# A change to a kernel

A Trainium2 kernel in raw Bass for eight cores. Each change is traced through the code before it is run; then its result is given, and at the end why.

## The inputs

From the reference program:

~~~python
kernel_name = 'mk_hybrid_d1_jaxref_1024_02ed6e'
~~~

The reference program's inputs, by name, type and shape, before any split over the cores:

~~~text
L0_attn_a_x: float32 [16, 2048, 1024]
L0_attn_a_Wq: float32 [1024, 1024]
L0_attn_a_bq: float32 [1024]
L0_attn_a_Wk: float32 [1024, 1024]
L0_attn_a_bk: float32 [1024]
L0_attn_a_Wv: float32 [1024, 1024]
L0_attn_a_bv: float32 [1024]
L0_attn_a_Wo: float32 [1024, 1024]
L0_attn_b_Wq: float32 [1024, 1024]
L0_attn_b_Wk: float32 [1024, 1024]
L0_attn_b_Wv: float32 [1024, 1024]
L0_attn_b_Wo: float32 [1024, 1024]
L0_attn_b_bo: float32 [1024]
L0_ffn_Wp1: float32 [1024, 128]
L0_ffn_bp1: float32 [128]
L0_ffn_Wp2: float32 [128, 8]
L0_ffn_bp2: float32 [8]
L0_ffn_W1: float32 [8, 1024, 2048]
L0_ffn_b1: float32 [8, 2048]
L0_ffn_W2: float32 [8, 2048, 1024]
L0_ffn_b2: float32 [8, 1024]
L0_ffn_Wo: float32 [1024, 1024]
L0_ffn_bo: float32 [1024]
~~~

## The kernel

This version passes the check below. Parts that the changes do not touch are left out, as marked.

~~~python
import numpy as np
from contextlib import ExitStack
import concourse.bass as bass
import concourse.mybir as mybir
from concourse.bass_utils import run_bass_kernel_spmd
from concourse.bass_core_rust import IndirectOffsetOnAxis
F32 = mybir.dt.float32
BF16 = mybir.dt.bfloat16
I32 = mybir.dt.int32
ALU = mybir.AluOpType
AX = mybir.AxisListType
AF = mybir.ActivationFunctionType
B, S, D = 16, 2048, 1024
H, HD = 16, 64
NSEQ = 2
NT = S // 128
NG = S // 512
NCH = D // 128
FF = 2048
NFC = FF // 128
NEXP, NAV = 8, 128
INV_SCALE_A = 1.0 / 32.0
SCALE_B = float(64 ** -0.25)
EPS_LN = 1e-5
EPS_B = 1e-6
TWO_PI_HI = float(np.float32(2 * np.pi))
TWO_PI_LO = float(2 * np.pi - np.float64(np.float32(2 * np.pi)))
KB = 1024
SEMS = (
# ... lines 30 to 44 left out
    "pmm",
    "pt1",
    "rope",
    "vmm",
    "vev",
    "qmm",
    "qev",
# ... lines 52 to 93 left out
class Table:
# ... lines 95 to 97 left out
        self.known = False
    def again(self):
        self.n = {}
        self.known = True
    def N(self, sem, key=None, by=1):
        self.n[sem] = self.n.get(sem, 0) + by
        if key is not None:
            self.at[sem, key] = self.n[sem]
        return by
    def V(self, sem, key):
        return self.at[sem, key] if self.known else self.at.get((sem, key), 1)
    def last(self, sem):
        return self.n[sem]
def emit(nc, T):
    N, V, last = T.N, T.V, T.last
    es = ExitStack()
    xin = nc.dram_tensor("xin", [NSEQ, S, D], F32, kind="ExternalInput")
    yout = nc.dram_tensor("yout", [NSEQ, S, D], F32, kind="ExternalOutput")
    xs = nc.dram_tensor("xs", [NSEQ, S, D], F32, kind="Internal")
    dr = {}
    for name, shape in [
        ("aWqT", [D, D]), ("aWkT", [D, D]), ("aWvT", [D, D]), ("aWoT", [D, D]),
        ("abq_fm", [128, NCH]), ("abk_fm", [128, NCH]), ("abv", [1, D]),
# ... lines 121 to 126 left out
    ]:
        dr[name] = nc.dram_tensor(name, shape, F32, kind="ExternalInput")
    sm = {name: es.enter_context(nc.semaphore(name)) for name in SEMS}
    place = [16512]
    def sb(name, shape, dt=F32):
        n = 4 if dt in (F32, I32) else 2
        for k in shape[1:]:
            n *= k
        t = nc.alloc_sbuf_tensor_at(name, shape, dt, offset=place[0])
        place[0] += (n + 31) // 32 * 32
        assert place[0] <= nc.sbuf_usable_end, name
        return t
    ident = sb("ident", [128, 128], BF16)
    psw = sb("psw", [128, 128], BF16)
    ones_b = sb("ones_b", [128, 64], BF16)
    one1 = sb("one1", [128, 1])
    mask2 = sb("mask2", [128, 2], BF16)
    rev8 = sb("rev8", [128, NEXP])
    grid = sb("grid", [128, NFC])
# ... lines 146 to 148 left out
    mv = sb("mv", [128, 8, 2])
    rn = sb("rn", [128, 8, 2])
    area = place[0]
    w_k, w_v, w_q, w_o = (sb(nm, [128, NCH, D], BF16) for nm in ("a_wk", "a_wv", "a_wq", "a_wo"))
    k_sb = sb("k_sb", [128, NCH, S], BF16)
    v_sb = sb("v_sb", [128, NT, D], BF16)
    ring5 = [sb(f"ring5_{i}", [128, NCH, 512], BF16) for i in range(5)]
    cos_t = sb("cos_t", [128, S], BF16)
    sin_t = sb("sin_t", [128, S], BF16)
    e_sb = sb("e_sb", [128, 4, 1024], BF16)
    pv_u = sb("pv_u", [128, 512])
    pv_s = sb("pv_s", [128, 512])
    raw = sb("raw", [128, 2, 512], BF16)
    rt1 = sb("rt1", [128, 2, 512], BF16)
    rt2 = sb("rt2", [128, 2, 512], BF16)
    a_xt = sb("a_xt", [128, 2, D])
    a_xn = sb("a_xn", [128, 1, D], BF16)
    bv_bc = sb("bv_bc", [128, D], BF16)
    bq_c = sb("bq_c", [128, NCH])
    bk_c = sb("bk_c", [128, NCH])
    place[0] = area + 64 * KB
    pos = sb("t_pos", [128, 512])
    ang = sb("t_ang", [128, 512])
    tq = sb("t_tq", [128, 512])
    tqi = sb("t_tqi", [128, 512], I32)
    tg1 = sb("t_g1", [128, 512])
    tsh = sb("t_sh", [128, 512])
    tcb = sb("t_cb", [128, 512])
    frow = sb("t_frow", [1, 128])
    fcol = sb("t_fcol", [128, 1])
    place[0] = area
    w1s = [sb(f"w1s{i}", [128, NCH, FF], BF16) for i in range(2)]
    w2s = sb("w2s", [128, NFC, D], BF16)
    wof = sb("wof", [128, NCH, D], BF16)
# ... lines 183 to 210 left out
    place[0] = area
# ... lines 212 to 230 left out
    wide = [es.enter_context(nc.psum_tensor(f"wide{i}", [128, 2, 512], F32)) for i in range(2)]
    bank = [es.enter_context(nc.psum_tensor(f"bank{i}", [128, 512], F32)) for i in range(4, 8)]
    half = [wide[0][:, 0, :], wide[0][:, 1, :], wide[1][:, 0, :], wide[1][:, 1, :]] + [b[:] for b in bank]
    def flip(i):
        return half[i].bitcast(BF16).rearrange("p (c t) -> p c t", c=NCH)
    def dsrc(n, s):
        return {"a": xin, "f": xs, "b": xs}[PH[n]][s]
    def ddst(n, s):
        return yout[s] if n == len(PH) - 1 else xs[s]
    def rows(ap, t):
        return ap[t * 128:(t + 1) * 128, :]
    PH = ("a", "f", "b", "f")
    def all_of(e, n):
        if n >= 0:
            e.wait_ge(sm["res"], V("res", (n, "end")))
    def pool_init(g):
        g.memset(ident[:], 0.0).then_inc(sm["const"], N("const"))
        g.memset(psw[:], 0.0).then_inc(sm["const"], N("const"))
        g.memset(mask2[:], 1.0).then_inc(sm["const"], N("const"))
        g.wait_ge(sm["const"], last("const"))
        g.affine_select(out=ident[:], in_=ident[:], compare_op=ALU.not_equal,
                        fill=1.0, base=0, pattern=[[-1, 128]], channel_multiplier=1)
        p3 = psw[:].rearrange("p (i two) -> p i two", two=2)
        g.affine_select(out=p3[:, :, 0], in_=p3[:, :, 0], compare_op=ALU.not_equal,
                        fill=-1.0, base=-1, pattern=[[-2, 64]], channel_multiplier=1)
        g.affine_select(out=p3[:, :, 1], in_=p3[:, :, 1], compare_op=ALU.not_equal,
                        fill=1.0, base=0, pattern=[[-2, 64]], channel_multiplier=1)
        g.affine_select(out=mask2[:, 0:1], in_=mask2[:, 0:1], compare_op=ALU.is_ge,
                        fill=0.0, base=63, pattern=[[0, 1]], channel_multiplier=-1)
        g.memset(ones_b[:], 1.0)
        g.memset(one1[:], 1.0)
        g.memset(mhalf[:], -0.5)
        g.memset(lnk[:], float(-np.log(SCALE_B)))
        g.iota(pos[:], pattern=[[1, 512]], base=0, channel_multiplier=0, allow_small_or_imprecise_dtypes=True)
        g.iota(rev8[:], pattern=[[-1, NEXP]], base=NEXP, channel_multiplier=0,
               allow_small_or_imprecise_dtypes=True)
        g.iota(grid[:], pattern=[[128, NFC]], base=0, channel_multiplier=1,
               allow_small_or_imprecise_dtypes=True)
        f3 = frow[:].rearrange("p (h i two) -> p h i two", h=2, two=2)
        for i in range(32):
            ins = g.memset(f3[:, :, i, :], float(np.float32(10000.0 ** (-i / 32.0))))
        ins.then_inc(sm["const"], N("const", "all"))
    def pool_rstd(g, n, k):
        g.wait_ge(sm["lns"], V("lns", (n, k)))
        g.tensor_scalar(rn[:, k % 8, 0:1], mv[:, k % 8, 1:2], EPS_LN, None, ALU.add).then_inc(sm["lnr"], N("lnr"))
        g.wait_ge(sm["lnr"], last("lnr"))
        g.tensor_tensor(rn[:, k % 8, 0:1], rn[:, k % 8, 0:1], mhalf[:, 0:1], ALU.pow).then_inc(sm["lnr"], N("lnr"))
        g.wait_ge(sm["lnr"], last("lnr"))
        g.tensor_scalar(rn[:, k % 8, 1:2], mv[:, k % 8, 0:1], rn[:, k % 8, 0:1], -1.0, ALU.mult, ALU.mult
                        ).then_inc(sm["lnr"], N("lnr", (n, k)))
    def load_w(g, n, nm, dst, src):
        for hf in range(2):
            g.dma_start(dst[:, hf * 4:hf * 4 + 4, :],
                        src.rearrange("(c p) j -> p c j", p=128)[:, hf * 4:hf * 4 + 4, :]
                        ).then_inc(sm[f"{nm}{hf}"], N(f"{nm}{hf}", n, 16))
    def pool_attn_a(g, n):
        load_w(g, n, "wk", w_k, dr["aWkT"])
        load_w(g, n, "wv", w_v, dr["aWvT"])
        g.dma_start(bv_bc[:], dr["abv"][0:1, :].partition_broadcast(128)).then_inc(sm["bv"], N("bv", n, 16))
        load_w(g, n, "wq", w_q, dr["aWqT"])
        load_w(g, n, "wo", w_o, dr["aWoT"])
        for s in range(NSEQ):
            k0 = s * 2 * NT
            for tt in range(4):
                pool_rstd(g, n, k0 + tt)
            for g_ in range(NG):
                for c in range(NCH):
                    pool_cos(g, "kev", (s, "k", g_, c), c, g_)
                if g_ + 1 < NG:
                    for tl in range(4):
                        pool_rstd(g, n, k0 + (g_ + 1) * 4 + tl)
            for c in range(NCH):
                pool_cos(g, "kev", (s, "q", 0, c), c, 0)
            for g_ in range(1, NG):
                for c in range(NCH):
                    pool_cos(g, "qev", (s, "q", g_, c), c, g_)
    def pool_cos(g, sem, key, c, g_):
        g.wait_ge(sm[sem], V(sem, key))
        prev = before_chunk(key, 2)
        if prev:
            g.wait_ge(sm["rope"], V("rope", prev))
        g.tensor_tensor(rt1[:, c % 2, :], raw[:, c % 2, :], cos_t[:, g_ * 512:(g_ + 1) * 512], ALU.mult
                        ).then_inc(sm["pt1"], N("pt1", key))
    CHUNKS = [(s, k, g_, c) for s in range(NSEQ) for k, g_ in
              [("k", 0), ("k", 1), ("k", 2), ("k", 3), ("q", 0), ("q", 1), ("q", 2), ("q", 3)]
              for c in range(NCH)]
    def before_chunk(key, by):
        i = CHUNKS.index(key) - by
        return CHUNKS[i] if i >= 0 else None
# ... lines 320 to 397 left out
    def load_x(sy, n, k, xt, nslot, s, t):
        sy.dma_start(xt[:, k % nslot, :], rows(dsrc(n, s), t)
                     ).then_inc(sm[f"ld{k % nslot}"], N(f"ld{k % nslot}", (n, k), 16))
    def store_x(sy, n, k, xt, nslot, s, t):
        i = stores[0] % 4
        if stores[0] >= 4:
            sy.wait_ge(sm[f"sd{i}"], last(f"sd{i}"))
        T.at["slot", (n, k)] = i
        sy.dma_start(rows(ddst(n, s), t), xt[:, k % nslot, :]
                     ).then_inc(sm[f"sd{i}"], N(f"sd{i}", (n, k), 16))
        stores[0] += 1
    def stored(sy, n, k):
        i = T.at["slot", (n, k)]
        sy.wait_ge(sm[f"sd{i}"], V(f"sd{i}", (n, k)))
    def all_stored(sy):
        for i in range(4):
            sy.wait_ge(sm[f"sd{i}"], last(f"sd{i}"))
    def sp_attn_a(sy, n):
        sy.dma_start(bq_c[:], dr["abq_fm"][:]).then_inc(sm["bq"], N("bq", n, 16))
        sy.dma_start(bk_c[:], dr["abk_fm"][:]).then_inc(sm["bk"], N("bk", n, 16))
        for s in range(NSEQ):
            k0 = s * 2 * NT
# ... lines 420 to 423 left out
                elif s > 0:
                    stored(sy, n, k - 2)
                load_x(sy, n, k, a_xt, 2, s, t)
            for t in range(NT):
                k = k0 + NT + t
                if t < 2:
                    sy.wait_ge(sm["lna"], V("lna", (n, k - 2)))
                else:
                    sy.wait_ge(sm["res"], V("res", (n, s, t - 2, 1)))
                    store_x(sy, n, k - 2, a_xt, 2, s, t - 2)
                    stored(sy, n, k - 2)
                load_x(sy, n, k, a_xt, 2, s, t)
            for t in range(NT - 2, NT):
                sy.wait_ge(sm["res"], V("res", (n, s, t, 1)))
                store_x(sy, n, k0 + NT + t, a_xt, 2, s, t)
    def sp_ffn(sy, n):
        all_of(sy, n - 1)
        all_stored(sy)
        for s in range(NSEQ):
            sy.dma_start(xl[:, s, :], dsrc(n, s)[S - 1:S, :].rearrange("o (c p) -> p (o c)", p=128),
                         allow_slow_non_contiguous=True).then_inc(sm["xl"], N("xl", (n, s), 16))
        sy.dma_start(wp1[:], dr["fWp1"].rearrange("(c p) f -> p c f", p=128)).then_inc(sm["rl0"], N("rl0", n, 16))
        sy.dma_start(bp1[:], dr["fbp1"][:]).then_inc(sm["rl1"], N("rl1", n, 16))
        sy.dma_start(wp2[:], dr["fWp2"][:]).then_inc(sm["rl2"], N("rl2", n, 16))
        sy.dma_start(bp2[:], dr["fbp2"][0:1, :].partition_broadcast(128)).then_inc(sm["rl3"], N("rl3", n, 16))
        sy.dma_start(bo_bc[:], dr["fbo"][0:1, :].partition_broadcast(128)).then_inc(sm["bo3"], N("bo3", n, 16))
        nk = NSEQ * NT
        for k in range(8):
# ... lines 452 to 481 left out
    def slot_x(s, g_):
        return ring5[(3 * s + g_) % 5]
    def slot_q(s, g_):
        return ring5[(3 * s + 4 + g_) % 5]
    def pe_a_flip(t, n, s, tt):
        k = s * 2 * NT + tt
        t.wait_ge(sm["lna"], V("lna", (n, k)))
        if tt > 1:
            t.wait_ge(sm["tra"], V("tra", (n, s, tt - 2)))
        pe_flip(t, a_xn[:, 0, :], 6 + tt % 2, "tr", (n, s, tt))
    def pe_chunk(t, n, s, kind, g_, c, w, wname):
        key = (s, kind, g_, c)
        prev = before_chunk(key, 2)
        if prev and prev[1:3] in (("k", 0), ("k", 1), ("k", 2), ("k", 3), ("q", 0)):
            t.wait_ge(sm["kev"], V("kev", prev))
        for cc in range(NCH):
            if c == 0 and cc % 4 == 0:
                t.wait_ge(sm[f"{wname}{cc // 4}"], V(f"{wname}{cc // 4}", n))
            ins = t.matmul(half[c % 2], w[:, cc, c * 128:(c + 1) * 128], slot_x(s, g_)[:, cc, :],
                           start=(cc == 0), stop=(cc == NCH - 1))
        ins.then_inc(sm["kmm"], N("kmm", key))
    def pe_swap(t, s, kind, g_, c):
        key = (s, kind, g_, c)
        t.wait_ge(sm["kev"], V("kev", key))
        prev = before_chunk(key, 2)
        if prev and prev[1:3] in (("k", 0), ("k", 1), ("k", 2), ("k", 3), ("q", 0)):
            t.wait_ge(sm["rope"], V("rope", (prev, "t2")))
        t.matmul(half[2 + c % 2], psw[:], raw[:, c % 2, :], start=True, stop=True
                 ).then_inc(sm["pmm"], N("pmm", key))
    def pe_attn_a(t, n, s):
        for tt in range(4):
            pe_a_flip(t, n, s, tt)
        for g_ in range(NG):
            t.wait_ge(sm["tra"], V("tra", (n, s, g_ * 4 + 3)))
            for c in range(NCH):
                pe_chunk(t, n, s, "k", g_, c, w_k, "wk")
                if c > 0:
                    pe_swap(t, s, "k", g_, c - 1)
            for u in range(8):
                tl, hf = u // 2, u % 2
                i = g_ * 8 + u
                if i > 1:
                    t.wait_ge(sm["vev"], V("vev", (s, i - 2)))
                for cc in range(NCH):
                    if u < 2 and g_ == 0 and cc % 4 == 0:
                        t.wait_ge(sm[f"wv{cc // 4}"], V(f"wv{cc // 4}", n))
                    ins = t.matmul(half[4 + u % 2], slot_x(s, g_)[:, cc, tl * 128:(tl + 1) * 128],
                                   w_v[:, cc, hf * 512:(hf + 1) * 512], start=(cc == 0), stop=(cc == NCH - 1))
                ins.then_inc(sm["vmm"], N("vmm", (s, i)))
                if u == 0:
                    pe_swap(t, s, "k", g_, NCH - 1)
                if g_ + 1 < NG and u in (4, 5, 6, 7):
                    pe_a_flip(t, n, s, (g_ + 1) * 4 + u - 4)
        for c in range(NCH):
            pe_chunk(t, n, s, "q", 0, c, w_q, "wq")
            if c > 0:
                pe_swap(t, s, "q", 0, c - 1)
        pe_swap(t, s, "q", 0, NCH - 1)
        t.wait_ge(sm["vev"], V("vev", (s, NG * 8 - 1)))
        t.wait_ge(sm["rope"], V("rope", (s, "q", 0, NCH - 1)))
        def place_of(i):
            return i // 128, i // 16 % 8, i % 16
        def scores(i):
            qg, hp, kc = place_of(i)
            if kc == 0 and qg > 0:
                t.wait_ge(sm["rope"], V("rope", (s, "q", qg, hp)))
            for hh in range(2):
                r = slice(hh * 64, hh * 64 + 64)
                ins = t.matmul(wide[i % 2][:, hh, :], k_sb[r, hp, kc * 128:(kc + 1) * 128],
                               slot_q(s, qg)[r, hp, :], start=True, stop=True)
            ins.then_inc(sm["st"], N("st", (s, i)))
        def values(i):
            qg, hp, kc = place_of(i)
            if kc == 0 and i > 0:
                t.wait_ge(sm["nev"], V("nev", (s, i // 16 - 1)))
            fl = dict(start=(kc == 0), stop=(kc == NT - 1), skip_group_check=True)
            for hh in range(2):
                r = slice(hh * 64, hh * 64 + 64)
                h0 = (2 * hp + hh) * 64
                t.matmul(half[4][r, :], v_sb[:, kc, h0:h0 + 64], e_sb[:, i % 4, hh * 512:(hh + 1) * 512],
                         tile_position=(0, hh * 64), **fl)
            for hh in range(2):
                r = slice(hh * 64, hh * 64 + 64)
                ins = t.matmul(half[5][r, :], ones_b[:], e_sb[:, i % 4, hh * 512:(hh + 1) * 512],
                               tile_position=(0, hh * 64), **fl)
            ins.then_inc(sm["pv"], N("pv", (s, i)))
        def out_mm(qg, u, cc, bk):
            tl, hf = u // 2, u % 2
            return t.matmul(half[bk], slot_q(s, qg)[:, cc, tl * 128:(tl + 1) * 128],
                            w_o[:, cc, hf * 512:(hf + 1) * 512], start=(cc == 0), stop=(cc == NCH - 1))
        def between(i):
            qg, r, kc = place_of(i)
            if kc < 8 and qg + 1 < NG:
                if kc == 0 and not (qg == 0 and r == 0):
                    t.wait_ge(sm["rope"], V("rope", (before_chunk((s, "q", qg + 1, r), 1), "t2")))
                ins = t.matmul(half[6], w_q[:, kc, r * 128:(r + 1) * 128], slot_x(s, qg + 1)[:, kc, :],
                               start=(kc == 0), stop=(kc == NCH - 1))
# ... lines 579 to 600 left out
        for i in range(n_st):
            t.wait_ge(sm["ex"], V("ex", (s, i)))
            if i + 2 < n_st:
                scores(i + 2)
            between(i)
            if i > 0:
                values(i - 1)
        values(n_st - 1)
        t.wait_ge(sm["nrm"], V("nrm", (s, NG * NCH - 1)))
        for u in range(8):
            if u > 0:
# ... lines 612 to 680 left out
    def pe_attn_b(t, n):
        all_of(t, n - 1)
        nj = NSEQ * NT
        C = [wide[1][:, 0, :].rearrange("p (c e) -> p c e", c=4), wide[1][:, 1, :].rearrange("p (c e) -> p c e", c=4)]
# ... lines 685 to 775 left out
                    ins.then_inc(sm["om"], N("om", (n, p, hf)))
    def pe_program(t):
        t.wait_ge(sm["const"], V("const", "all"))
        t.matmul(half[0][:, 0:1], frow[:], one1[0:1, :], start=True, stop=True).then_inc(sm["frq"], N("frq"))
        t.wait_ge(sm["tab"], V("tab", "fcol"))
        for s in range(NSEQ):
            pe_attn_a(t, 0, s)
        pe_ffn(t, 1)
        pe_attn_b(t, 2)
        pe_ffn(t, 3)
    def dve_init(v):
        def step(ins, key=None):
            ins.then_inc(sm["tab"], N("tab", key))
            v.wait_ge(sm["tab"], last("tab"))
        v.wait_ge(sm["const"], V("const", "all"))
        v.wait_ge(sm["frq"], last("frq") if T.known else 1)
        step(v.tensor_copy(fcol[:], half[0][:, 0:1]), "fcol")
        for b in range(NG):
            sl = slice(b * 512, (b + 1) * 512)
            step(v.tensor_scalar(ang[:], pos[:], float(b * 512), fcol[:], ALU.add, ALU.mult))
            step(v.tensor_scalar(tq[:], ang[:], float(1.0 / (2 * np.pi)), 0.5, ALU.mult, ALU.add))
            step(v.tensor_copy(tqi[:], tq[:]))
            step(v.tensor_copy(tq[:], tqi[:]))
            step(v.scalar_tensor_tensor(tcb[:], tq[:], -TWO_PI_HI, ang[:], ALU.mult, ALU.add))
            for lim, cmp, fix in ((np.pi, ALU.is_gt, ALU.add), (-np.pi, ALU.is_lt, ALU.subtract)):
                step(v.tensor_single_scalar(tg1[:], tcb[:], float(lim), cmp))
                step(v.tensor_tensor(tq[:], tq[:], tg1[:], fix))
            step(v.scalar_tensor_tensor(ang[:], tq[:], -TWO_PI_HI, ang[:], ALU.mult, ALU.add))
            step(v.tensor_scalar_mul(tq[:], tq[:], -TWO_PI_LO))
            step(v.tensor_add(ang[:], ang[:], tq[:]))
            v.tensor_scalar(ang[:], ang[:], float(np.pi), float(-np.pi), ALU.min, ALU.max
                            ).then_inc(sm["tab"], N("tab", (b, "ang")))
            v.wait_ge(sm["sin"], V("sin", (b, 1)))
            step(v.tensor_mul(tcb[:], tsh[:], tsh[:]))
            step(v.tensor_scalar(cos_t[:, sl], tcb[:], -2.0, 1.0, ALU.mult, ALU.add), (b, "end"))
    def dve_stats(v, n, k, xt, nslot):
        x = xt[:, k % nslot, :]
        v.wait_ge(sm[f"ld{k % nslot}"], V(f"ld{k % nslot}", (n, k)))
        for h2 in range(2):
            ins = v.bn_stats(st6[:, k % 8, h2, :], x[:, h2 * 512:(h2 + 1) * 512])
        ins.then_inc(sm["lns"], N("lns"))
        v.wait_ge(sm["lns"], last("lns"))
        v.bn_aggr(mv[:, k % 8, :], st6[:, k % 8, :, :]).then_inc(sm["lns"], N("lns", (n, k)))
    def dve_rotate(v, key, psem, bk, dst):
        s, kind, g_, c = key
        v.wait_ge(sm[psem], V(psem, key))
        v.tensor_tensor(rt2[:, c % 2, :], half[bk], sin_t[:, g_ * 512:(g_ + 1) * 512], ALU.mult
                        ).then_inc(sm["rope"], N("rope", (key, "t2")))
        v.wait_ge(sm["rope"], last("rope"))
        v.wait_ge(sm["pt1"], V("pt1", key))
        v.tensor_tensor(dst, rt1[:, c % 2, :], rt2[:, c % 2, :], ALU.add).then_inc(sm["rope"], N("rope", key))
    def dve_attn_a(v, n, s):
        k0 = s * 2 * NT
        for tt in range(4):
            dve_stats(v, n, k0 + tt, a_xt, 2)
        for g_ in range(NG):
            sl = slice(g_ * 512, (g_ + 1) * 512)
            for c in range(NCH):
                dve_rotate(v, (s, "k", g_, c), "pmm", 2 + c % 2, k_sb[:, c, sl])
            for u in range(8):
                i = g_ * 8 + u
                if u % 2 == 0 and g_ + 1 < NG:
                    dve_stats(v, n, k0 + (g_ + 1) * 4 + u // 2, a_xt, 2)
                v.wait_ge(sm["vmm"], V("vmm", (s, i)))
                if i == 0 and s == 0:
                    v.wait_ge(sm["bv"], V("bv", n))
                hf = u % 2
                v.tensor_tensor(v_sb[:, g_ * 4 + u // 2, hf * 512:(hf + 1) * 512], half[4 + hf],
                                bv_bc[:, hf * 512:(hf + 1) * 512], ALU.add).then_inc(sm["vev"], N("vev", (s, i)))
        for c in range(NCH):
            dve_rotate(v, (s, "q", 0, c), "pmm", 2 + c % 2, slot_q(s, 0)[:, c, :])
        def evict(i):
            v.wait_ge(sm["pv"], V("pv", (s, i * 16 + 15)))
            if i > 0:
                v.wait_ge(sm["nrm"], V("nrm", (s, i - 1)))
            v.tensor_copy(pv_s[:], half[5])
            v.tensor_copy(pv_u[:], half[4]).then_inc(sm["nev"], N("nev", (s, i)))
        def normalize(i):
            v.wait_ge(sm["nev"], last("nev"))
            v.reciprocal(pv_s[:], pv_s[:]).then_inc(sm["nrm"], N("nrm"))
            v.wait_ge(sm["nrm"], last("nrm"))
            v.tensor_tensor(slot_q(s, i // 8)[:, i % 8, :], pv_u[:], pv_s[:], ALU.mult
                            ).then_inc(sm["nrm"], N("nrm", (s, i)))
        def residual(u, bk):
            tt, hf = u // 2, u % 2
            k = k0 + NT + tt
            if hf == 0:
                v.wait_ge(sm[f"ld{k % 2}"], V(f"ld{k % 2}", (n, k)))
            v.wait_ge(sm["om"], V("om", (n, s, tt, hf)))
            x = a_xt[:, k % 2, hf * 512:(hf + 1) * 512]
            v.tensor_tensor(x, x, half[bk], ALU.add).then_inc(sm["res"], N("res", (n, s, tt, hf)))
        for i in range(NG * NCH + 1):
            qg, r = i // 8, i % 8
# ... lines 869 to 887 left out
        def step(ins, key=None):
            ins.then_inc(sm["rdv"], N("rdv", key))
            v.wait_ge(sm["rdv"], last("rdv"))
# ... lines 891 to 921 left out
    def dve_ffn(v, n):
        def flip_out(k):
            v.wait_ge(sm["tr"], V("tr", (n, k)))
            v.tensor_copy(f_xnT[k // 4 % 2][:, :, k % 4 * 128:(k % 4 + 1) * 128], flip(6 + k % 2)
                          ).then_inc(sm["trd"], N("trd", (n, k)))
        for k in range(4):
            dve_stats(v, n, k, f_xt, 8)
        dve_router(v, n)
        for k in range(4):
            flip_out(k)
        for G in range(2 * NG):
            for tl in range(4):
                k = G * 4 + tl
                if G + 1 < 2 * NG:
                    dve_stats(v, n, k + 4, f_xt, 8)
                v.wait_ge(sm["lnr"], V("lnr", (n, k)))
                v.tensor_scalar_add(r1[:, tl:tl + 1], rn[:, k % 8, 0:1], 1.0).then_inc(sm["prep"], N("prep"))
                v.wait_ge(sm["prep"], last("prep"))
                v.wait_ge(sm["lna"], V("lna", (n, k)))
                v.tensor_scalar(f_xt[:, k % 8, :], f_xt[:, k % 8, :], r1[:, tl:tl + 1], rn[:, k % 8, 1:2],
                                ALU.mult, ALU.add).then_inc(sm["prep"], N("prep", (n, k)))
            if G + 1 < 2 * NG:
                for tl in range(4):
                    flip_out((G + 1) * 4 + tl)
            for u in range(8):
                k, hf = G * 4 + u // 2, u % 2
                x = f_xt[:, k % 8, hf * 512:(hf + 1) * 512]
                v.wait_ge(sm["padd"], V("padd", (n, k)))
                v.wait_ge(sm["om"], V("om", (n, k, hf)))
                v.scalar_tensor_tensor(x, half[4 + hf], 0.3, x, ALU.mult, ALU.add
                                       ).then_inc(sm["res"], N("res", (n, k, hf)))
        T.at["res", (n, "end")] = last("res")
    def dve_attn_b(v, n):
# ... lines 955 to 959 left out
        def residual(j):
            v.wait_ge(sm["padd"], V("padd", (n, j)))
            for hf in range(2):
                x = b_xt[:, j % 6, hf * 512:(hf + 1) * 512]
                v.wait_ge(sm["om"], V("om", (n, j, hf)))
                v.tensor_tensor(x, x, half[6 + hf], ALU.add).then_inc(sm["res"], N("res", (n, j, hf)))
        for j in range(2):
            dve_stats(v, n, j, b_xt, 6)
        for j in range(nj + 2):
# ... lines 969 to 987 left out
            if j < nj:
# ... lines 989 to 1000 left out
                v.reduce_sum(sm16[:], eq[:, j % 2, :].rearrange("p (h d) -> p h d", h=H), axis=AX.X
                             ).then_inc(sm["qsm"], N("qsm"))
                v.wait_ge(sm["qsm"], last("qsm"))
                v.reciprocal(sm16[:], sm16[:]).then_inc(sm["qsm"], N("qsm", (n, j, "rec")))
                v.wait_ge(sm["kex"], V("kex", (n, j)))
# ... lines 1006 to 1010 left out
                    dve_stats(v, n, j + 2, b_xt, 6)
        T.at["res", (n, "end")] = last("res")
    def dve_program(v):
        dve_init(v)
        for s in range(NSEQ):
            dve_attn_a(v, 0, s)
        dve_ffn(v, 1)
        dve_attn_b(v, 2)
        dve_ffn(v, 3)
    def act_init(a):
        for b in range(NG):
            a.wait_ge(sm["tab"], V("tab", (b, "ang")))
            if b > 0:
                a.wait_ge(sm["tab"], V("tab", (b - 1, "end")))
            a.activation(tsh[:], ang[:], AF.Sin, scale=0.5).then_inc(sm["sin"], N("sin", (b, 0)))
            a.activation(sin_t[:, b * 512:(b + 1) * 512], ang[:], AF.Sin).then_inc(sm["sin"], N("sin", (b, 1)))
    def act_ln(a, n, k, xt, nslot, xn, nxn):
        a.wait_ge(sm["lnr"], V("lnr", (n, k)))
        a.activation(xn[:, k % nxn, :], xt[:, k % nslot, :], AF.Identity,
                     bias=rn[:, k % 8, 1:2], scale=rn[:, k % 8, 0:1]).then_inc(sm["lna"], N("lna", (n, k)))
    def act_attn_a(a, n, s):
        k0 = s * 2 * NT
        def tile(tt):
            if tt > 0:
                a.wait_ge(sm["tr"], V("tr", (n, s, tt - 1)))
            act_ln(a, n, k0 + tt, a_xt, 2, a_xn, 1)
        def flip_out(tt):
            a.wait_ge(sm["tr"], V("tr", (n, s, tt)))
            a.copy(slot_x(s, tt // 4)[:, :, tt % 4 * 128:(tt % 4 + 1) * 128], flip(6 + tt % 2)
                   ).then_inc(sm["tra"], N("tra", (n, s, tt)))
        def chunk(kind, g_, c, bias):
            key = (s, kind, g_, c)
            a.wait_ge(sm["kmm"], V("kmm", key))
            prev = before_chunk(key, 2)
            if prev:
                psem = "pmm" if prev[1] == "k" or prev[2] == 0 else "qpm"
                a.wait_ge(sm[psem], V(psem, prev))
                a.wait_ge(sm["pt1"], V("pt1", prev))
            a.activation(raw[:, c % 2, :], half[c % 2], AF.Identity, bias=bias[:, c:c + 1]
                         ).then_inc(sm["kev"], N("kev", key))
        for tt in range(4):
            tile(tt)
            flip_out(tt)
        a.wait_ge(sm["bk"], V("bk", n))
        a.wait_ge(sm["bq"], V("bq", n))
        for g_ in range(NG):
            for c in range(NCH):
                chunk("k", g_, c, bk_c)
            if g_ + 1 < NG:
                for tl in range(4):
                    tile((g_ + 1) * 4 + tl)
                    flip_out((g_ + 1) * 4 + tl)
        for c in range(NCH):
            chunk("q", 0, c, bq_c)
        for i in range(NG * NCH * NT):
            a.wait_ge(sm["st"], V("st", (s, i)))
            if i >= 4:
                a.wait_ge(sm["pv"], V("pv", (s, i - 4)))
            elif s > 0:
                a.wait_ge(sm["pv"], V("pv", (s - 1, NG * NCH * NT - 4 + i)))
            a.activation(e_sb[:, i % 4, :], wide[i % 2][:].rearrange("p a b -> p (a b)"), AF.Exp, scale=INV_SCALE_A
                         ).then_inc(sm["ex"], N("ex", (s, i)))
    def act_ffn(a, n):
        def tile(k):
            if k > 1:
                a.wait_ge(sm["tr"], V("tr", (n, k - 2)))
            act_ln(a, n, k, f_xt, 8, f_xn, 2)
# ... lines 1078 to 1106 left out
    def act_attn_b(a, n):
        nj = NSEQ * NT
        att8 = half[4].rearrange("p (c t) -> p c t", c=NCH)
        def tile(j):
            if j > 1:
                a.wait_ge(sm["tr"], V("tr", (n, j - 2)))
            act_ln(a, n, j, b_xt, 6, b_xn, 2)
        def flip_out(j):
            a.wait_ge(sm["tr"], V("tr", (n, j)))
            if j > 1:
                a.wait_ge(sm["bv_"], V("bv_", (n, j - 2, 1)))
            a.copy(b_xnT[:, j % 2, :, :], flip(5)).then_inc(sm["tra"], N("tra", (n, j)))
# ... lines 1119 to 1141 left out
        for j in range(nj + 1):
# ... lines 1143 to 1146 left out
            if j < nj:
# ... lines 1148 to 1155 left out
                if j > 1:
                    a.wait_ge(sm["ks"], V("ks", (n, j - 2)))
                    a.wait_ge(sm["ctx"], V("ctx", (n, j - 2, 1 if (j - 2) % NT < NT - 1 else 0)))
                for hf in range(2):
                    a.wait_ge(sm["bv_"], V("bv_", (n, j, hf)))
                    a.copy(vb[:, j % 2, hf * 512:(hf + 1) * 512], half[hf]).then_inc(sm["vcp"], N("vcp", (n, j, hf)))
            if p >= 0:
                attention_out(p, 1)
# ... lines 1164 to 1167 left out
            if j + 2 < nj:
                tile(j + 2)
    def act_program(a):
        act_init(a)
        for s in range(NSEQ):
            act_attn_a(a, 0, s)
        act_ffn(a, 1)
        act_attn_b(a, 2)
        act_ffn(a, 3)
# ... lines 1177 to 1232 left out
~~~

## The check

Each version is built for the chip and then run in the instruction-level simulator with its race detector on. The run must end, and the outputs must be finite and agree with the reference within bounds. A version can fail by a data race, a semaphore race, a deadlock, NaN or inf, wrong values, a read of memory that it has not written, or a refusal by the build. The simulator fills memory that was never written with NaN and refuses most reads of bytes that still belong to an earlier tile. The race detector takes semaphore waits and drains, with what follows from them, as order. Queue order serves between TensorE's matmuls and transposes, except in the row-tile case below; on another engine it does not order a compute instruction's write after an earlier compute instruction's read, whatever the distance. It also counts as data races, when nothing orders them, two engines on one PSUM bank and 32-partition quadrant, reads included; two matmuls from different row tiles of one tiling mode into one bank and quadrant; and two Pool instructions in which different Q7 cores both read or both write the same 16 partitions, the cores being counted from each operand's start partition. A wait on an engine's compute instruction covers its earlier compute instructions. Most reads of SBUF or PSUM bytes last written under another tensor's name are refused, padding included.

## Change 1, to the kernel above

~~~diff
--- before.py
+++ after.py
@@ -138,7 +138,6 @@
         return t
     ident = sb("ident", [128, 128], BF16)
     psw = sb("psw", [128, 128], BF16)
-    ones_b = sb("ones_b", [128, 64], BF16)
     one1 = sb("one1", [128, 1])
     mask2 = sb("mask2", [128, 2], BF16)
     rev8 = sb("rev8", [128, NEXP])
@@ -151,19 +150,21 @@
     area = place[0]
     w_k, w_v, w_q, w_o = (sb(nm, [128, NCH, D], BF16) for nm in ("a_wk", "a_wv", "a_wq", "a_wo"))
     k_sb = sb("k_sb", [128, NCH, S], BF16)
-    v_sb = sb("v_sb", [128, NT, D], BF16)
+    v_all = sb("v_all", [128, NT * D + 128], BF16)
+    v_sb = v_all[:, 64:64 + NT * D].rearrange("p (t d) -> p t d", t=NT)
     ring5 = [sb(f"ring5_{i}", [128, NCH, 512], BF16) for i in range(5)]
     cos_t = sb("cos_t", [128, S], BF16)
     sin_t = sb("sin_t", [128, S], BF16)
     e_sb = sb("e_sb", [128, 4, 1024], BF16)
-    pv_u = sb("pv_u", [128, 512])
+    pv_x = sb("pv_x", [128, 2, 512])
+    bv_bc = sb("bv_bc", [128, D], BF16)
+    place[0] -= 2 * KB
     pv_s = sb("pv_s", [128, 512])
     raw = sb("raw", [128, 2, 512], BF16)
     rt1 = sb("rt1", [128, 2, 512], BF16)
     rt2 = sb("rt2", [128, 2, 512], BF16)
     a_xt = sb("a_xt", [128, 2, D])
     a_xn = sb("a_xn", [128, 1, D], BF16)
-    bv_bc = sb("bv_bc", [128, D], BF16)
     bq_c = sb("bq_c", [128, NCH])
     bk_c = sb("bk_c", [128, NCH])
     place[0] = area + 64 * KB
@@ -174,8 +175,11 @@
     tg1 = sb("t_g1", [128, 512])
     tsh = sb("t_sh", [128, 512])
     tcb = sb("t_cb", [128, 512])
+    tcs = sb("t_cs", [128, 2, 512], BF16)
+    sels = sb("t_sels", [128, NG, 128], BF16)
     frow = sb("t_frow", [1, 128])
     fcol = sb("t_fcol", [128, 1])
+    poff = sb("t_poff", [128, 1])
     place[0] = area
     w1s = [sb(f"w1s{i}", [128, NCH, FF], BF16) for i in range(2)]
     w2s = sb("w2s", [128, NFC, D], BF16)
@@ -247,6 +251,7 @@
         g.memset(ident[:], 0.0).then_inc(sm["const"], N("const"))
         g.memset(psw[:], 0.0).then_inc(sm["const"], N("const"))
         g.memset(mask2[:], 1.0).then_inc(sm["const"], N("const"))
+        g.memset(sels[:], 0.0).then_inc(sm["const"], N("const"))
         g.wait_ge(sm["const"], last("const"))
         g.affine_select(out=ident[:], in_=ident[:], compare_op=ALU.not_equal,
                         fill=1.0, base=0, pattern=[[-1, 128]], channel_multiplier=1)
@@ -257,7 +262,13 @@
                         fill=1.0, base=0, pattern=[[-2, 64]], channel_multiplier=1)
         g.affine_select(out=mask2[:, 0:1], in_=mask2[:, 0:1], compare_op=ALU.is_ge,
                         fill=0.0, base=63, pattern=[[0, 1]], channel_multiplier=-1)
-        g.memset(ones_b[:], 1.0)
+        for b in range(NG):
+            s4 = sels[:, b, :].rearrange("p (h i two) -> p h i two", h=2, two=2)
+            g.affine_select(out=s4, in_=s4, compare_op=ALU.not_equal, fill=1.0, base=-32 * b,
+                            pattern=[[0, 2], [-1, 32], [0, 2]], channel_multiplier=1)
+            g.memset(poff[32 * b:32 * b + 32, :], float(512 * b))
+        g.memset(v_all[:, 0:64], 1.0)
+        g.memset(v_all[:, 64 + NT * D:], 1.0)
         g.memset(one1[:], 1.0)
         g.memset(mhalf[:], -0.5)
         g.memset(lnk[:], float(-np.log(SCALE_B)))
@@ -266,9 +277,9 @@
                allow_small_or_imprecise_dtypes=True)
         g.iota(grid[:], pattern=[[128, NFC]], base=0, channel_multiplier=1,
                allow_small_or_imprecise_dtypes=True)
-        f3 = frow[:].rearrange("p (h i two) -> p h i two", h=2, two=2)
+        f3 = frow[:].rearrange("p (b i) -> p b i", b=NG)
         for i in range(32):
-            ins = g.memset(f3[:, :, i, :], float(np.float32(10000.0 ** (-i / 32.0))))
+            ins = g.memset(f3[:, :, i], float(np.float32(10000.0 ** (-i / 32.0))))
         ins.then_inc(sm["const"], N("const", "all"))
     def pool_rstd(g, n, k):
         g.wait_ge(sm["lns"], V("lns", (n, k)))
@@ -286,19 +297,20 @@
     def pool_attn_a(g, n):
         load_w(g, n, "wk", w_k, dr["aWkT"])
         load_w(g, n, "wv", w_v, dr["aWvT"])
-        g.dma_start(bv_bc[:], dr["abv"][0:1, :].partition_broadcast(128)).then_inc(sm["bv"], N("bv", n, 16))
         load_w(g, n, "wq", w_q, dr["aWqT"])
         load_w(g, n, "wo", w_o, dr["aWoT"])
         for s in range(NSEQ):
             k0 = s * 2 * NT
+            if s > 0:
+                g.wait_ge(sm["nrm"], V("nrm", (s - 1, NG * NCH - 1)))
+            g.dma_start(bv_bc[:], dr["abv"][0:1, :].partition_broadcast(128)).then_inc(sm["bv"], N("bv", (n, s), 16))
             for tt in range(4):
                 pool_rstd(g, n, k0 + tt)
             for g_ in range(NG):
                 for c in range(NCH):
+                    if g_ + 1 < NG and c % 2 == 1:
+                        pool_rstd(g, n, k0 + (g_ + 1) * 4 + c // 2)
                     pool_cos(g, "kev", (s, "k", g_, c), c, g_)
-                if g_ + 1 < NG:
-                    for tl in range(4):
-                        pool_rstd(g, n, k0 + (g_ + 1) * 4 + tl)
             for c in range(NCH):
                 pool_cos(g, "kev", (s, "q", 0, c), c, 0)
             for g_ in range(1, NG):
@@ -508,30 +520,39 @@
             t.wait_ge(sm["rope"], V("rope", (prev, "t2")))
         t.matmul(half[2 + c % 2], psw[:], raw[:, c % 2, :], start=True, stop=True
                  ).then_inc(sm["pmm"], N("pmm", key))
+    def pe_tables(t):
+        t.wait_ge(sm["tab"], V("tab", "cos"))
+        t.wait_ge(sm["sin"], V("sin", "sin"))
+        for i in range(2 * NG):
+            if i > 1:
+                t.wait_ge(sm["sin"], V("sin", i - 2))
+            t.matmul(half[4 + i % 2], sels[:, i // 2, :], tcs[:, i % 2, :], start=True, stop=True
+                     ).then_inc(sm["frq"], N("frq", i))
     def pe_attn_a(t, n, s):
         for tt in range(4):
             pe_a_flip(t, n, s, tt)
+        if s == 0:
+            pe_tables(t)
         for g_ in range(NG):
             t.wait_ge(sm["tra"], V("tra", (n, s, g_ * 4 + 3)))
             for c in range(NCH):
                 pe_chunk(t, n, s, "k", g_, c, w_k, "wk")
-                if c > 0:
-                    pe_swap(t, s, "k", g_, c - 1)
-            for u in range(8):
-                tl, hf = u // 2, u % 2
-                i = g_ * 8 + u
-                if i > 1:
-                    t.wait_ge(sm["vev"], V("vev", (s, i - 2)))
-                for cc in range(NCH):
-                    if u < 2 and g_ == 0 and cc % 4 == 0:
-                        t.wait_ge(sm[f"wv{cc // 4}"], V(f"wv{cc // 4}", n))
-                    ins = t.matmul(half[4 + u % 2], slot_x(s, g_)[:, cc, tl * 128:(tl + 1) * 128],
-                                   w_v[:, cc, hf * 512:(hf + 1) * 512], start=(cc == 0), stop=(cc == NCH - 1))
-                ins.then_inc(sm["vmm"], N("vmm", (s, i)))
-                if u == 0:
-                    pe_swap(t, s, "k", g_, NCH - 1)
-                if g_ + 1 < NG and u in (4, 5, 6, 7):
-                    pe_a_flip(t, n, s, (g_ + 1) * 4 + u - 4)
+                if (g_, c) != (0, 0):
+                    pe_swap(t, *before_chunk((s, "k", g_, c), 1))
+                if g_ + 1 < NG and c >= 4:
+                    pe_a_flip(t, n, s, (g_ + 1) * 4 + c - 4)
+        for i in range(NG * 8):
+            g_, tl, hf = i // 8, i // 2 % 4, i % 2
+            if i > 1:
+                t.wait_ge(sm["vev"], V("vev", (s, i - 2)))
+            for cc in range(NCH):
+                if i < 2 and cc % 4 == 0:
+                    t.wait_ge(sm[f"wv{cc // 4}"], V(f"wv{cc // 4}", n))
+                ins = t.matmul(half[4 + hf], slot_x(s, g_)[:, cc, tl * 128:(tl + 1) * 128],
+                               w_v[:, cc, hf * 512:(hf + 1) * 512], start=(cc == 0), stop=(cc == NCH - 1))
+            ins.then_inc(sm["vmm"], N("vmm", (s, i)))
+            if i == 0:
+                pe_swap(t, s, "k", NG - 1, NCH - 1)
         for c in range(NCH):
             pe_chunk(t, n, s, "q", 0, c, w_q, "wq")
             if c > 0:
@@ -552,18 +573,14 @@
             ins.then_inc(sm["st"], N("st", (s, i)))
         def values(i):
             qg, hp, kc = place_of(i)
-            if kc == 0 and i > 0:
-                t.wait_ge(sm["nev"], V("nev", (s, i // 16 - 1)))
-            fl = dict(start=(kc == 0), stop=(kc == NT - 1), skip_group_check=True)
+            v0 = 64 + kc * D + 2 * hp * 64
             for hh in range(2):
-                r = slice(hh * 64, hh * 64 + 64)
-                h0 = (2 * hp + hh) * 64
-                t.matmul(half[4][r, :], v_sb[:, kc, h0:h0 + 64], e_sb[:, i % 4, hh * 512:(hh + 1) * 512],
-                         tile_position=(0, hh * 64), **fl)
-            for hh in range(2):
-                r = slice(hh * 64, hh * 64 + 64)
-                ins = t.matmul(half[5][r, :], ones_b[:], e_sb[:, i % 4, hh * 512:(hh + 1) * 512],
-                               tile_position=(0, hh * 64), **fl)
+                if kc == 0 and i > 0:
+                    t.wait_ge(sm["nev"], V("nev", (s, i // 16 - 1, hh)))
+                lo, hi = (v0, 64 + NT * D) if hh == 0 else (0, v0 + 64)
+                w = bass.AP(v_all, lo, [[NT * D + 128, 128], [hi - lo, 2], [1, 64]])
+                ins = t.matmul(half[4 + hh], w, e_sb[:, i % 4, hh * 512:(hh + 1) * 512],
+                               start=(kc == 0), stop=(kc == NT - 1))
             ins.then_inc(sm["pv"], N("pv", (s, i)))
         def out_mm(qg, u, cc, bk):
             tl, hf = u // 2, u % 2
@@ -776,38 +793,33 @@
                     ins.then_inc(sm["om"], N("om", (n, p, hf)))
     def pe_program(t):
         t.wait_ge(sm["const"], V("const", "all"))
-        t.matmul(half[0][:, 0:1], frow[:], one1[0:1, :], start=True, stop=True).then_inc(sm["frq"], N("frq"))
-        t.wait_ge(sm["tab"], V("tab", "fcol"))
+        t.matmul(half[0][:, 0:1], frow[:], one1[0:1, :], start=True, stop=True).then_inc(sm["frq"], N("frq", "col"))
         for s in range(NSEQ):
             pe_attn_a(t, 0, s)
         pe_ffn(t, 1)
         pe_attn_b(t, 2)
         pe_ffn(t, 3)
-    def dve_init(v):
+    def dve_tables(v):
         def step(ins, key=None):
             ins.then_inc(sm["tab"], N("tab", key))
             v.wait_ge(sm["tab"], last("tab"))
-        v.wait_ge(sm["const"], V("const", "all"))
-        v.wait_ge(sm["frq"], last("frq") if T.known else 1)
-        step(v.tensor_copy(fcol[:], half[0][:, 0:1]), "fcol")
-        for b in range(NG):
-            sl = slice(b * 512, (b + 1) * 512)
-            step(v.tensor_scalar(ang[:], pos[:], float(b * 512), fcol[:], ALU.add, ALU.mult))
-            step(v.tensor_scalar(tq[:], ang[:], float(1.0 / (2 * np.pi)), 0.5, ALU.mult, ALU.add))
-            step(v.tensor_copy(tqi[:], tq[:]))
-            step(v.tensor_copy(tq[:], tqi[:]))
-            step(v.scalar_tensor_tensor(tcb[:], tq[:], -TWO_PI_HI, ang[:], ALU.mult, ALU.add))
-            for lim, cmp, fix in ((np.pi, ALU.is_gt, ALU.add), (-np.pi, ALU.is_lt, ALU.subtract)):
-                step(v.tensor_single_scalar(tg1[:], tcb[:], float(lim), cmp))
-                step(v.tensor_tensor(tq[:], tq[:], tg1[:], fix))
-            step(v.scalar_tensor_tensor(ang[:], tq[:], -TWO_PI_HI, ang[:], ALU.mult, ALU.add))
-            step(v.tensor_scalar_mul(tq[:], tq[:], -TWO_PI_LO))
-            step(v.tensor_add(ang[:], ang[:], tq[:]))
-            v.tensor_scalar(ang[:], ang[:], float(np.pi), float(-np.pi), ALU.min, ALU.max
-                            ).then_inc(sm["tab"], N("tab", (b, "ang")))
-            v.wait_ge(sm["sin"], V("sin", (b, 1)))
-            step(v.tensor_mul(tcb[:], tsh[:], tsh[:]))
-            step(v.tensor_scalar(cos_t[:, sl], tcb[:], -2.0, 1.0, ALU.mult, ALU.add), (b, "end"))
+        v.wait_ge(sm["frq"], V("frq", "col"))
+        step(v.tensor_copy(fcol[:], half[0][:, 0:1]))
+        step(v.tensor_scalar(ang[:], pos[:], poff[:], fcol[:], ALU.add, ALU.mult))
+        step(v.tensor_scalar(tq[:], ang[:], float(1.0 / (2 * np.pi)), 0.5, ALU.mult, ALU.add))
+        step(v.tensor_copy(tqi[:], tq[:]))
+        step(v.tensor_copy(tq[:], tqi[:]))
+        step(v.scalar_tensor_tensor(tcb[:], tq[:], -TWO_PI_HI, ang[:], ALU.mult, ALU.add))
+        for lim, cmp, fix in ((np.pi, ALU.is_gt, ALU.add), (-np.pi, ALU.is_lt, ALU.subtract)):
+            step(v.tensor_single_scalar(tg1[:], tcb[:], float(lim), cmp))
+            step(v.tensor_tensor(tq[:], tq[:], tg1[:], fix))
+        step(v.scalar_tensor_tensor(ang[:], tq[:], -TWO_PI_HI, ang[:], ALU.mult, ALU.add))
+        step(v.tensor_scalar_mul(tq[:], tq[:], -TWO_PI_LO))
+        step(v.tensor_add(ang[:], ang[:], tq[:]))
+        step(v.tensor_scalar(ang[:], ang[:], float(np.pi), float(-np.pi), ALU.min, ALU.max), "ang")
+        v.wait_ge(sm["sin"], V("sin", "half"))
+        step(v.tensor_mul(tcb[:], tsh[:], tsh[:]))
+        step(v.tensor_scalar(tcs[:, 0, :], tcb[:], -2.0, 1.0, ALU.mult, ALU.add), "cos")
     def dve_stats(v, n, k, xt, nslot):
         x = xt[:, k % nslot, :]
         v.wait_ge(sm[f"ld{k % nslot}"], V(f"ld{k % nslot}", (n, k)))
@@ -828,34 +840,43 @@
         k0 = s * 2 * NT
         for tt in range(4):
             dve_stats(v, n, k0 + tt, a_xt, 2)
+        if s == 0:
+            dve_tables(v)
         for g_ in range(NG):
             sl = slice(g_ * 512, (g_ + 1) * 512)
             for c in range(NCH):
+                if g_ + 1 < NG and c % 2 == 0:
+                    dve_stats(v, n, k0 + (g_ + 1) * 4 + c // 2, a_xt, 2)
+                if s == 0 and g_ == 0 and c == 0:
+                    v.wait_ge(sm["sin"], V("sin", 2 * NG - 1))
                 dve_rotate(v, (s, "k", g_, c), "pmm", 2 + c % 2, k_sb[:, c, sl])
-            for u in range(8):
-                i = g_ * 8 + u
-                if u % 2 == 0 and g_ + 1 < NG:
-                    dve_stats(v, n, k0 + (g_ + 1) * 4 + u // 2, a_xt, 2)
-                v.wait_ge(sm["vmm"], V("vmm", (s, i)))
-                if i == 0 and s == 0:
-                    v.wait_ge(sm["bv"], V("bv", n))
-                hf = u % 2
-                v.tensor_tensor(v_sb[:, g_ * 4 + u // 2, hf * 512:(hf + 1) * 512], half[4 + hf],
-                                bv_bc[:, hf * 512:(hf + 1) * 512], ALU.add).then_inc(sm["vev"], N("vev", (s, i)))
+        for i in range(NG * 8):
+            tt, hf = i // 2, i % 2
+            v.wait_ge(sm["vmm"], V("vmm", (s, i)))
+            if i == 0:
+                v.wait_ge(sm["bv"], V("bv", (n, s)))
+            v.tensor_tensor(v_sb[:, tt, hf * 512:(hf + 1) * 512], half[4 + hf],
+                            bv_bc[:, hf * 512:(hf + 1) * 512], ALU.add).then_inc(sm["vev"], N("vev", (s, i)))
         for c in range(NCH):
             dve_rotate(v, (s, "q", 0, c), "pmm", 2 + c % 2, slot_q(s, 0)[:, c, :])
         def evict(i):
             v.wait_ge(sm["pv"], V("pv", (s, i * 16 + 15)))
             if i > 0:
                 v.wait_ge(sm["nrm"], V("nrm", (s, i - 1)))
-            v.tensor_copy(pv_s[:], half[5])
-            v.tensor_copy(pv_u[:], half[4]).then_inc(sm["nev"], N("nev", (s, i)))
+            for hh in range(2):
+                v.tensor_copy(pv_x[:, hh, :], half[4 + hh]).then_inc(sm["nev"], N("nev", (s, i, hh)))
         def normalize(i):
+            dst = slot_q(s, i // 8)[:, i % 8, :]
             v.wait_ge(sm["nev"], last("nev"))
+            v.tensor_copy(pv_s[0:64, :], pv_x[64:128, 0, :])
+            v.tensor_copy(pv_s[64:128, :], pv_x[0:64, 1, :]).then_inc(sm["nrm"], N("nrm"))
+            v.wait_ge(sm["nrm"], last("nrm"))
             v.reciprocal(pv_s[:], pv_s[:]).then_inc(sm["nrm"], N("nrm"))
             v.wait_ge(sm["nrm"], last("nrm"))
-            v.tensor_tensor(slot_q(s, i // 8)[:, i % 8, :], pv_u[:], pv_s[:], ALU.mult
-                            ).then_inc(sm["nrm"], N("nrm", (s, i)))
+            for hh in range(2):
+                r = slice(hh * 64, hh * 64 + 64)
+                ins = v.tensor_tensor(dst[r, :], pv_x[r, hh, :], pv_s[r, :], ALU.mult)
+            ins.then_inc(sm["nrm"], N("nrm", (s, i)))
         def residual(u, bk):
             tt, hf = u // 2, u % 2
             k = k0 + NT + tt
@@ -1011,19 +1032,19 @@
                     dve_stats(v, n, j + 2, b_xt, 6)
         T.at["res", (n, "end")] = last("res")
     def dve_program(v):
-        dve_init(v)
         for s in range(NSEQ):
             dve_attn_a(v, 0, s)
         dve_ffn(v, 1)
         dve_attn_b(v, 2)
         dve_ffn(v, 3)
-    def act_init(a):
-        for b in range(NG):
-            a.wait_ge(sm["tab"], V("tab", (b, "ang")))
-            if b > 0:
-                a.wait_ge(sm["tab"], V("tab", (b - 1, "end")))
-            a.activation(tsh[:], ang[:], AF.Sin, scale=0.5).then_inc(sm["sin"], N("sin", (b, 0)))
-            a.activation(sin_t[:, b * 512:(b + 1) * 512], ang[:], AF.Sin).then_inc(sm["sin"], N("sin", (b, 1)))
+    def act_tables(a):
+        a.wait_ge(sm["tab"], V("tab", "ang"))
+        a.activation(tsh[:], ang[:], AF.Sin, scale=0.5).then_inc(sm["sin"], N("sin", "half"))
+        a.activation(tcs[:, 1, :], ang[:], AF.Sin).then_inc(sm["sin"], N("sin", "sin"))
+        for i in range(2 * NG):
+            b, dst = i // 2, (cos_t, sin_t)[i % 2]
+            a.wait_ge(sm["frq"], V("frq", i))
+            a.copy(dst[:, b * 512:(b + 1) * 512], half[4 + i % 2]).then_inc(sm["sin"], N("sin", i))
     def act_ln(a, n, k, xt, nslot, xn, nxn):
         a.wait_ge(sm["lnr"], V("lnr", (n, k)))
         a.activation(xn[:, k % nxn, :], xt[:, k % nslot, :], AF.Identity,
@@ -1051,15 +1072,20 @@
         for tt in range(4):
             tile(tt)
             flip_out(tt)
+        if s == 0:
+            act_tables(a)
         a.wait_ge(sm["bk"], V("bk", n))
         a.wait_ge(sm["bq"], V("bq", n))
         for g_ in range(NG):
             for c in range(NCH):
+                if g_ + 1 < NG and c in (2, 4, 6, 7):
+                    tt = (g_ + 1) * 4 + (c // 2 - 1 if c < 7 else 3)
+                    if tt > (g_ + 1) * 4:
+                        flip_out(tt - 1)
+                    tile(tt)
                 chunk("k", g_, c, bk_c)
             if g_ + 1 < NG:
-                for tl in range(4):
-                    tile((g_ + 1) * 4 + tl)
-                    flip_out((g_ + 1) * 4 + tl)
+                flip_out((g_ + 1) * 4 + 3)
         for c in range(NCH):
             chunk("q", 0, c, bq_c)
         for i in range(NG * NCH * NT):
@@ -1168,7 +1194,6 @@
             if j + 2 < nj:
                 tile(j + 2)
     def act_program(a):
-        act_init(a)
         for s in range(NSEQ):
             act_attn_a(a, 0, s)
         act_ffn(a, 1)
~~~

### Trace

1. Diff, in order.
- `ones_b` is removed.
- `v_all` is [128, 16512] BF16, with `v_sb` a view from element 64.
- `pv_u` becomes `pv_x` (4 KiB), and `pv_s` is laid on `bv_bc` by `place[0] -= 2 * KB`.
- New table buffers are `tcs`, `sels` and `poff`.
- `pool_init`: memset and affine_select of `sels`, four memsets of `poff` at partitions 0/32/64/96, ones at both ends of `v_all`, and a new `frow` order.
- `pool_attn_a`: `bv` load per s, rstd interleaved into the K chunks.
- PE: `pe_tables` on half[4]/[5]; flips in K chunks 4..7; V after all K; `values` as two 128-column matmuls.
- DVE: `dve_tables`, stats in even chunks, a two-part evict, a new normalize.
- ACT: `act_tables`, tiles at c = 2, 4, 6, 7.

2. Space. Base 16512; ident, psw, one1, mask2, rev8 and grid add 672; mv and rn add 128. Lines 146 to 148 are left out; the names used (`st6`, `mhalf`, `lnk`) suggest 384+32+32. Area would start at 17760. The attention part is 65536+32768+33024+40960+8192+8192+4096+2048+6144+8192+2048+64 = 211264, so the end is 229024, against 224 KiB = 229376. Net growth is 256-128 = 128 bytes. It fits if the usable end is the active size; part of this is unseen.

3. Table overlay. It starts at area+64 KiB: 7×2048 + 2048 + 1024 + 512 + 32 + 32 = 17984 bytes, inside `k_sb` (32768). Can a k_sb write hit a table still in use? DVE waits `V("sin", 2 * NG - 1)` before the first rotate. ACT's last copy waited frq 7, so PE has read `sels` and `tcs`. DVE's own reads are closed by `step`.

4. Table values. `frow` gives partition 32b+i the frequency i, and `poff` gives 512b. `sels[:, b, :]` is 1 where p = 32b+i for column (h, i, two), so matmul 2b sends cos rows of block b to 128 partitions and 2b+1 sends sin. The product with 1 is exact in BF16. i=0 uses `tcs[:,0]` into `cos_t`; i=7 uses `tcs[:,1]` into `sin_t`, block 3. Values hold.

5. Removed wait on `fcol`: does PE overwrite half[0] before DVE copies it? `pe_tables` waits tab "cos", later than that copy, and precedes chunk (k,0,0). Banks 4 and 5 are reused at i>1 after sin i-2, and by V only after PE has waited on `kev`, which follows ACT's table copies. Pool reads `cos_t` after the same `kev`. Closed.

6. Deadlock in K, for group g. DVE c=0 makes stats +0; Pool c=1 makes rstd +0 before cos 1; ACT c=2 makes tile +0 and then chunk 2. PE c=4: chunk 4 needs kev 2, swap 3 needs kev 3, then flip +0. ACT c=4 waits tr +0, makes tile +1 (lnr +1 from Pool c=3, stats at DVE c=2), then chunk 4. PE c=5 swap 4 gets kev 4. ACT c=6 needs tr +1 from PE c=5 and lnr +2 from Pool c=5; DVE c=4 stats +2 needs a load after lna +0, already made. ACT c=7 needs tr +2, behind chunk 6 and swap 5, with kev 5 done; lnr +3 follows DVE c=6, whose load follows lna +1. The last flip +3 comes at PE c=7, behind swap 6 and kev 6. No cycle. The final swap (k,3,7) comes at V i=0, before q chunk 1 needs it.

7. Ring lifetime with V moved late. For s=0 x uses slots 0..3 and q0 uses slot 4; q1 overwrites slot 0 only in attention, after V. For s=1 x uses 3,4,0,1 and q0 slot 2; PE order and `tr` put those writes behind s=0.

8. `values`. hh=0: offset 64+kc*1024+hp*128, second block at 16448, step at most 16384; last element 16511, in row. hh=1: ones at 0, second block at v0+64, at most 16384, last element 16447. The step fits the 16-bit field and stays in the tensor. Bank 4 holds numerator in rows 0-63 and sum in 64-127; bank 5 is reversed. Normalize copies `pv_x[64:128, 0]` and `pv_x[0:64, 1]` across and multiplies matching rows. Bank reuse waits `nev` per hh. Evict waits `nrm` of i-1; at s=1, i=0 the order passes through PE and `om`.

9. `pv_s` over `bv_bc`: s=0's pv_s write follows `pv`, for which PE waited the last `vev`. The s=1 DMA waits nrm (0,31), and DVE waits bv at 32. Each name is written before it is read.

10. New Pool memsets at other start partitions. `g.memset(poff[32 * b:32 * b + 32, :], ...)` for b=1 starts at partition 32. The check counts cores from the operand's start, so core 0 writes 32-47 and core 1 writes 48-63. Just before it, `g.affine_select(out=s4, ...)` for b=1 starts at partition 0, so core 2 writes 32-47 and core 3 writes 48-63. Does a wait divide them? The only one, `g.wait_ge(sm["const"], last("const"))`, stands before all the selects, and neither instruction carries an increment. The Trainium skill's GPSIMD Engine Reference says that consecutive Pool instructions are no barrier between cores.

11. Are the bytes disjoint? Yes: `poff` and `sels` differ. Yet the check names two Pool instructions whose different cores "both read or both write the same 16 partitions", without requiring shared bytes, and counts even two reads. b=2 and b=3 repeat the case, and the next full-width select or the `v_all` memset pairs with them again. The earlier printed init operands all start at partition 0, where cores and partitions agree. No line closes this.

12. Left out: parts of `pe_attn_a`, `dve_attn_b`, `pool_ffn` and others, with possible old keys or prefetches; not guessed at.

13. Weighing. Values, space, slot lifetimes and the K interleave hold up as far as printed. The unordered `poff` memset beside full-width Pool writes meets the check's core rule at start-up on every run, before anything else. The doubt is whether the detector applies it to disjoint bytes. The forecast is a data race in `pool_init`.

Verdict before the run: it fails with a data race (chance of passing: 36 in 100).

### Result

The version was refused by the build.

~~~text
AssertionError: matmul: the stationary operand (lhsT) lowers to [[16512, 128], [16384, 2], [1, 64]], which must be a [K, M] pattern with exactly one free dimension (got 3 dims including the partition dim); slice or rearrange lhsT so its free dims merge (the compiler back end: "RHS AP can only have one free dimension")
  line 1205, in _: pe_program(e)
  line 798, in pe_program: pe_attn_a(t, 0, s)
  line 624, in pe_attn_a: values(i - 1)
  line 582, in values: ins = t.matmul(half[4 + hh], w, e_sb[:, i % 4, hh * 512:(hh + 1) * 512],
~~~

## Trying a fix

The message rejects the stationary operand of `values`: partition step 16512, then two free dims, [16384, 2] and [1, 64], where one is allowed. For `hh=0`, `kc=0`, `hp=0`, `lo` is 64 and `hi` 16448, hence 16384. Step 8 checked only bounds and step width. The dims merge only if `hi - lo` is 64, which no pass gives: `hh=1` starts at 128. The `bass.AP` line set it off. A repair needs one free dimension per stationary operand. Contiguous `[V|ones|V]` blocks would take 24576 columns instead of 16512, 16128 more bytes, against the 352 of step 2. Two 64-column matmuls per head, on its bank's two column tiles, keep the new bank layout, the shared ones, `pv_x` and the split eviction. No other printed matmul uses such a pattern.

~~~diff
--- before.py
+++ after.py
@@ -574,12 +574,14 @@
         def values(i):
             qg, hp, kc = place_of(i)
-            v0 = 64 + kc * D + 2 * hp * 64
+            fl = dict(start=(kc == 0), stop=(kc == NT - 1), skip_group_check=True)
             for hh in range(2):
                 if kc == 0 and i > 0:
                     t.wait_ge(sm["nev"], V("nev", (s, i // 16 - 1, hh)))
-                lo, hi = (v0, 64 + NT * D) if hh == 0 else (0, v0 + 64)
-                w = bass.AP(v_all, lo, [[NT * D + 128, 128], [hi - lo, 2], [1, 64]])
-                ins = t.matmul(half[4 + hh], w, e_sb[:, i % 4, hh * 512:(hh + 1) * 512],
-                               start=(kc == 0), stop=(kc == NT - 1))
+                h0 = (2 * hp + hh) * 64
+                for ct in range(2):
+                    r = slice(ct * 64, ct * 64 + 64)
+                    w = v_sb[:, kc, h0:h0 + 64] if ct == hh else v_all[:, 0:64]
+                    ins = t.matmul(half[4 + hh][r, :], w, e_sb[:, i % 4, hh * 512:(hh + 1) * 512],
+                                   tile_position=(0, ct * 64), **fl)
             ins.then_inc(sm["pv"], N("pv", (s, i)))
         def out_mm(qg, u, cc, bk):
~~~

Every stationary operand is now 64 adjacent columns. Bank 4 still gets values below and sums above, bank 5 the reverse, so `evict` and `normalize` fit. The two groups of a bank lie in different quadrants, so neither start clears the other; `pv` follows the last of four matmuls and no space is added. The hidden risk is step 10: the `poff` memsets from partitions 32, 64 and 96 stand unordered beside full-width Pool writes. That keeps the chance below even. Chance of passing: 45 in 100.

The patched version failed with a data race.

~~~text
RaceCondition: Serialization hazard (Pool instruction with Q7 core 2 writing SBUF partitions 32-47 then Pool instruction with Q7 core 0 writing SBUF partitions 32-47): the earlier instruction is Pool instruction #15 and engine Pool is only synchronized with Pool instructions through #8 when the current instruction issues; two Q7 cores both reading, or both writing, the same 16 SBUF partitions at the same time can corrupt data and hang the Pool engine (seen on trn2 hardware). Make the Pool engine wait for the earlier instruction's completion before it issues the current one.
Earlier instruction:
I-31766 :  PL TensorScalarAffineSelect out=[dt.bfloat16@t_sels_86_set+128:[[512, 128], [1, 128]]] in=[R[Pool_val_1065353216_31767], dt.bfloat16@t_sels_86_set+128:[[512, 128], [1, 128]]] base=-32 pattern=[[0, 2], [-1, 32], [0, 2]] channel_multiplier=1 compare_op=AluOpType.not_equal fill_value=nan 
[cut]
~~~

### A second try, on top of the first

The build now gets through, so the first fault is gone; the one it hid, of step 10, shows. Pool instruction 15, the `sels` select printed with `base=-32` (b=1), starts at partition 0, so core 2 writes 32-47. The `poff` memset that follows starts at partition 32, so core 0 writes 32-47. Pool is synchronized only through 8, which fits the wait behind the opening memsets. Different tensors do not help: the rule counts partitions. The memsets for b=2 and b=3, and the full-width select or memset after each, meet the same rule. A repair needs a wait before the shifted memsets and one after. Among themselves the four share no partitions, so grouped behind the existing wait they need only one more. The tool's message is cut at the end.

~~~diff
--- before.py
+++ after.py
@@ -254,4 +254,7 @@
         g.memset(sels[:], 0.0).then_inc(sm["const"], N("const"))
         g.wait_ge(sm["const"], last("const"))
+        for b in range(NG):
+            g.memset(poff[32 * b:32 * b + 32, :], float(512 * b)).then_inc(sm["const"], N("const"))
+        g.wait_ge(sm["const"], last("const"))
         g.affine_select(out=ident[:], in_=ident[:], compare_op=ALU.not_equal,
                         fill=1.0, base=0, pattern=[[-1, 128]], channel_multiplier=1)
@@ -267,5 +270,4 @@
             g.affine_select(out=s4, in_=s4, compare_op=ALU.not_equal, fill=1.0, base=-32 * b,
                             pattern=[[0, 2], [-1, 32], [0, 2]], channel_multiplier=1)
-            g.memset(poff[32 * b:32 * b + 32, :], float(512 * b))
         g.memset(v_all[:, 0:64], 1.0)
         g.memset(v_all[:, 64 + NT * D:], 1.0)
~~~

The existing wait orders the full-width memsets before the `poff` group, and the new one orders the group before every later Pool instruction. Each `poff` memset increments `const`; the key `all` is recorded later, so TensorE's wait rises by four with it. The remaining printed init operands start at partition 0. No bytes are added. What remains is risk from the untested rest of the change: the table overlay, the late V phase, the new eviction. Chance of passing: 70 in 100.

The patched version passed the check.

The run confirms that the build refusal and the race are gone; the patched version was not run on a chip. The patch cures both faults, the race with two waits round the `poff` group. It gives up the 128-column matmuls: `values` again issues four of 64. "Every stationary operand is now 64 adjacent columns" holds for `values` alone; `pe_chunk` takes 128. The "352" rests on left-out lines, likely at best. The memset of `v_all[:, 64 + NT * D:]` now serves no printed read and could go.

## Why change 1 failed

The build decides the first case: its message allows a stationary operand one free dimension, whatever its bounds. Before the change, `values` passed `v_sb[:, kc, h0:h0 + 64]` and `ones_b[:]`, each a single run.

The second rule, in the race message, counts partitions, not bytes: where different Q7 cores both read, or both write, the same 16 in two Pool instructions, a wait or an explicit drain is needed between. Until `poff`, every printed operand of `pool_init` started at partition 0.

On a chip. The build refuses this version, so no program exists and nothing reaches a chip.

The trace in hindsight. Step 8 went wrong. It computed the very operand and closed it with "The step fits the 16-bit field and stays in the tensor." Range and step width were checked; that a stationary operand may have several free dimensions was assumed. A merge test (step against 64) would have shown the fault.

Steps 10 and 11 hold. The first try's run reported that race with the cores and partitions that step 10 had counted, and settled the doubt that step 13 left: disjoint bytes do not excuse it. Step 13 forecast it as the result, met "before anything else", but a build refusal comes before any run, so it stayed hidden until the operand was mended. The patched version, with a wait on each side of the `poff` memsets, passed.

To carry over. When a change gives a matmul a new stationary operand, hand-built or as a view, test whether its free dims merge into one (outer step equal to inner count times inner step), besides checking bounds and step width.
